# A change to a kernel

A Trainium2 kernel in raw Bass for eight cores. Each change is traced through the code before it is run; then its result is given, and at the end why.

## The inputs

From the reference program:

~~~python
kernel_name = 'mk_sandwich_d2_jaxref_1024_851b07'
~~~

The reference program's inputs, by name, type and shape, before any split over the cores:

~~~text
L0_attn_x: float32 [16, 2048, 1024]
L0_attn_wq_w: float32 [1024, 1024]
L0_attn_wq_b: float32 [1024]
L0_attn_wk_w: float32 [1024, 1024]
L0_attn_wk_b: float32 [1024]
L0_attn_wv_w: float32 [1024, 1024]
L0_attn_wv_b: float32 [1024]
L0_attn_wo_w: float32 [1024, 1024]
L0_attn_wo_b: float32 [1024]
L0_ffn_W_r: float32 [1024, 1024]
L0_ffn_W_k: float32 [1024, 1024]
L0_ffn_W_v: float32 [1024, 1024]
L0_ffn_mu_r: float32 [1024]
L0_ffn_mu_k: float32 [1024]
L1_attn_Wqkv: float32 [3072, 1024]
L1_attn_Wout: float32 [1024, 1024]
L1_ffn_w_gate: int32 [3072, 1024]
L1_ffn_w_up: int32 [3072, 1024]
L1_ffn_w_down: int32 [1024, 3072]
~~~

## The kernel

This version passes the check below. Parts that the changes do not touch are left out, as marked.

~~~python
import numpy as np
import ml_dtypes
from contextlib import ExitStack
import concourse.bass as bass
import concourse.mybir as mybir
from concourse.bass_utils import run_bass_kernel_spmd
F32 = mybir.dt.float32
BF16 = mybir.dt.bfloat16
I32 = mybir.dt.int32
ALU = mybir.AluOpType
AF = mybir.ActivationFunctionType
AX = mybir.AxisListType.X
NCORES = 8
D = 1024
# ... lines 15 to 17 left out
NSTRIPE = TOK // STRIPE
TPS = 4
NCH = D // 128
# ... lines 21 to 39 left out
class Stream:
# ... lines 41 to 49 left out
        self.s_xn, self.s_T = new("xn"), new("dma_transposed")
        self.s_mvo, self.s_lno = new("out_mean_var"), new("out_params")
        self.s_ap = new("out_added")
# ... lines 53 to 79 left out
    def leave(self, e, me):
        e.drain().then_inc(self.s_end[me], 1)
class Flow:
    def __init__(self, nc, stack, tag, st, cd, x_in, x_out, k, eps_out=EPS):
        self.tag, self.cd, self.k, self.st = tag, cd, k, st
        self.x_in, self.x_out, self.eps_out = x_in, x_out, eps_out
        self.N0 = 4 * NSTRIPE * k
        self.ident = st.ident
        self.sems = Sems(nc, stack, tag)
        self.s_T, self.s_lno, self.s_ap = st.s_T, st.s_lno, st.s_ap
# ... lines 90 to 99 left out
    def sp_x(self, e, n):
        st, g = self.st, self.N0 + n
        if g >= 4:
            e.wait_ge(st.s_xn, g - st.NXL + 1)
        b = g - 4 * NSTRIPE
        if b >= 0:
            e.wait_ge(st.s_st[b % st.NXT], 16 * (b // st.NXT + 1))
        e.dma_start(st.xbuf(g), self.rows(n)).then_inc(st.xsem(g)[0], 16)
    def dve_stats_in(self, e, n):
        st, g = self.st, self.N0 + n
        q, x = g % 4, st.xbuf(g)
        loaded, count = st.xsem(g)
        e.wait_ge(loaded, count)
        for hh in range(2):
            e.bn_stats(st.sti[:, q * 12 + hh * 6:q * 12 + hh * 6 + 6],
                       x[:, hh * 512:hh * 512 + 512])
        if g >= 4:
            e.wait_ge(st.s_lni, g - 3)
        e.drain()
        e.bn_aggr(st.mvi[:, 2 * q:2 * q + 2],
                  st.sti[:, q * 12:q * 12 + 12]).then_inc(st.s_mvi, 1)
    def pool_params(self, e, mv, rs, nb, q, eps):
        st = self.st
        e.tensor_scalar(st.ve, mv[:, 2 * q + 1:2 * q + 2], eps, None,
                        ALU.add).then_inc(st.s_pp, 1)
# ... lines 125 to 129 left out
        return e.tensor_scalar(nb[:, q:q + 1], mv[:, 2 * q:2 * q + 1],
                               rs[:, q:q + 1], -1.0, ALU.mult, ALU.mult)
    def pool_params_in(self, e, n):
        st, g = self.st, self.N0 + n
        e.wait_ge(st.s_mvi, g + 1)
        if g >= 4:
            e.wait_ge(st.s_xn, g - 3)
        self.pool_params(e, st.mvi, st.rsi, st.nbi, g % 4, EPS).then_inc(st.s_lni, 1)
    def act_xn(self, e, n):
        st, g = self.st, self.N0 + n
        q = g % 4
        e.wait_ge(st.s_lni, g + 1)
        if n >= 4:
            e.wait_ge(st.s_T, 16 * (self.tr_x(n - 4) + 1))
        e.activation(st.xn[g % st.NXN], st.xbuf(g), AF.Identity,
                     bias=st.nbi[:, q:q + 1],
                     scale=st.rsi[:, q:q + 1]).then_inc(st.s_xn, 1)
# ... lines 147 to 150 left out
    def sp_tr(self, e, i, dst, src):
        if i >= 1:
            e.wait_ge(self.s_T, 16 * i)
        e.dma_start_transpose(dst, src).then_inc(self.s_T, 16)
    def sp_tr_x(self, e, n):
        st, g = self.st, self.N0 + n
        e.wait_ge(st.s_xn, g + 1)
        if n % 4 == 0:
            self.sp_wait_xnT(e, n // 4)
        self.sp_tr(e, self.tr_x(n), self.x_cols(n), st.xn[g % st.NXN])
    def sp_x_again(self, e, n):
        st, g = self.st, self.N0 + n
        r = g % st.NXT
        if g >= st.NXT:
            e.wait_ge(st.s_st[r], 16 * (g // st.NXT))
        else:
            e.wait_ge(st.s_xn, g + 3)
        e.dma_start(st.xt[r], self.rows(n)).then_inc(st.s_xt[r], 16)
    def dve_stats_out(self, e, n, half, src):
        q = n % 4
        e.bn_stats(self.st.sto[:, q * 12 + half * 6:q * 12 + half * 6 + 6], src)
    def dve_aggr_out(self, e, n):
        st, g = self.st, self.N0 + n
# ... lines 174 to 176 left out
        e.drain()
        e.bn_aggr(st.mvo[:, 2 * q:2 * q + 2],
                  st.sto[:, q * 12:q * 12 + 12]).then_inc(st.s_mvo, 1)
    def pool_params_out(self, e, n):
        st, g = self.st, self.N0 + n
        e.wait_ge(st.s_mvo, g + 1)
        self.pool_params(e, st.mvo, st.rso, st.nbo, g % 4,
                         self.eps_out).then_inc(st.s_lno, 1)
    def dve_add(self, e, n, halves):
        st, g = self.st, self.N0 + n
# ... lines 187 to 189 left out
        e.tensor_scalar(xt, xt, st.nbo[:, q:q + 1], None, ALU.add)
        e.drain()
        for half in range(2):
            h = xt[:, half * 512:half * 512 + 512]
            e.scalar_tensor_tensor(h, halves[half], st.rso[:, q:q + 1], h,
                                   ALU.mult, ALU.add).then_inc(st.s_ap, 1)
    def act_norm(self, e, n):
        g, o = self.N0 + n, self.outb[n % 2]
        q = g % 4
        e.wait_ge(self.s_lno, g + 1)
        e.activation(o, o, AF.Identity, bias=self.nbo[:, q:q + 1],
                     scale=self.rso[:, q:q + 1]).then_inc(self.s_nrm, 1)
    def dve_final(self, e, n):
        st, g = self.st, self.N0 + n
        xt = st.xt[g % st.NXT]
        e.wait_ge(st.s_xt[g % st.NXT], 16 * (g // st.NXT + 1))
        e.wait_ge(self.s_nrm, n + 1)
        e.tensor_tensor(xt, xt, self.outb[n % 2], ALU.add).then_inc(st.s_ap, 2)
    def pool_store(self, e, n):
        st, g = self.st, self.N0 + n
        r = g % st.NXT
        e.wait_ge(st.s_ap, 2 * g + 2)
        e.dma_start(self.rows_out(n), st.xt[r]).then_inc(st.s_st[r], 16)
    def dve_norm_out(self, e, n):
        g, o = self.N0 + n, self.outb[n % 2]
        q = g % 4
        e.wait_ge(self.s_lno, g + 1)
        e.tensor_scalar(o, o, self.rso[:, q:q + 1], self.nbo[:, q:q + 1],
                        ALU.mult, ALU.add).then_inc(self.s_nrm, 1)
    def pool_final(self, e, n):
        st, g = self.st, self.N0 + n
        xt = st.xt[g % st.NXT]
        e.wait_ge(st.s_xt[g % st.NXT], 16 * (g // st.NXT + 1))
        e.wait_ge(self.s_nrm, n + 1)
        e.tensor_tensor(xt, xt, self.outb[n % 2], ALU.add).then_inc(st.s_ap, 2)
    def rows_out(self, n):
        return self.x_out[n * 128:(n + 1) * 128, :]
    @staticmethod
    def pool_load(e, sbuf, dram, cols, sem):
        e.dma_start(sbuf, dram.rearrange("(c p) h -> p c h", p=128)[:, :, cols]
                    ).then_inc(sem, 16)
class L0Attn(Flow):
    def __init__(self, nc, stack, sb, ps, st, cd, x_in, x_out, k):
        P = "p1"
        self.wq = sb(P + "_wq", [128, NCH * D], BF16)
        self.wk = sb(P + "_wk", [128, NCH * D], BF16)
        self.wv = sb(P + "_wv", [128, NCH * D], BF16)
        self.wo = sb(P + "_wo", [128, NCH * D], BF16)
        self.bq = sb(P + "_bq", [128, NCH], F32)
        self.bk = sb(P + "_bk", [128, NCH], F32)
        self.bvb = sb(P + "_bvb", [128, D], BF16)
        self.bob = sb(P + "_bob", [128, D], BF16)
        self.mask4 = sb(P + "_mask4", [128, 512], BF16)
        super().__init__(nc, stack, P, st, cd, x_in, x_out, k)
        self.xnT = sb(P + "_xnT", [128, NCH * 512], BF16)
        self.qf = sb(P + "_qf", [128, NCH * 512], BF16)
        self.kf = sb(P + "_kf", [128, TPS * D], BF16)
        self.vst = sb(P + "_vst", [128, TPS * D], BF16)
        self.ktm = sb(P + "_ktm", [128, TPS * D], BF16)
        self.sT = [sb(P + f"_sT{i}", [128, 2048], BF16) for i in range(2)]
        self.stb = [sb(P + f"_stb{i}", [128, 512], BF16) for i in range(2)]
        self.ofm = [sb(P + f"_ofm{i}", [128, D], BF16) for i in range(2)]
        self.outb = [sb(P + f"_out{i}", [128, D], F32) for i in range(2)]
        self.pj = [ps(P + f"_pj{i}", [128, 512], F32) for i in range(5)]
# ... lines 254 to 261 stand in the diff
        self.s_smm, self.s_msk = n("scores"), n("masked")
        self.s_omm, self.s_dmm = n("omm"), n("state_mm")
        self.s_scp, self.s_oev = n("state_bf16"), n("ofm")
        self.s_wmm, self.s_wf, self.s_nrm = n("wmm"), n("wf"), n("out_normed")
        self.ring = []
    def tr_k(self, s, t):
        return 4 + 8 * s + t
    def tr_x(self, n):
        return n if n < 4 else 8 * (n // 4) + n % 4
# ... lines 271 to 274 left out
    def sp_wait_xnT(self, e, u):
        if u >= 1:
            e.wait_ge(self.s_vmm, 8 * u)
    def sp_tr_k(self, e, s, t):
        e.wait_ge(self.s_kf, 8 * s + 8)
        if s >= 1:
            e.wait_ge(self.s_dmm, 4 * s)
        self.sp_tr(e, self.tr_k(s, t),
                   self.ktm[:, t * D:(t + 1) * D].rearrange(
                       "p (c w) -> p c w", c=NCH),
# ... lines 285 to 297 stand in the diff
            self.sp_x(e, n + 5)
            if s >= 1:
                self.sp_x_again(e, n - 1)
            for t in range(TPS):
# ... lines 302 to 312 stand in the diff
                (self.wv, "l0a_wvT"), (self.wo, "l0a_woT"))[i // 2]
        cols = slice((i % 2) * 512, (i % 2) * 512 + 512)
        self.pool_load(e, w.rearrange("p (c h) -> p c h", c=NCH)[:, :, cols],
                       self.cd[d], cols, self.s_w[i])
    def pool(self, e):
        e.memset(self.st.mhalf, -0.5)
        self.pool_weight(e, 0)
        self.pool_weight(e, 1)
        for t in range(TPS):
            self.pool_params_in(e, t)
        for i in range(2, 6):
            self.pool_weight(e, i)
        e.dma_start(self.bvb, self.cd["l0a_bvb"]).then_inc(self.s_bb[0], 16)
        self.pool_weight(e, 6)
        self.pool_weight(e, 7)
        e.dma_start(self.bob, self.cd["l0a_bob"]).then_inc(self.s_bb[1], 16)
        for s in range(NSTRIPE):
            n = 4 * s
            if s >= 1:
                self.pool_params_out(e, n - 1)
                self.pool_store(e, n - 2)
            for t in range(TPS):
                self.pool_params_in(e, n + 4 + t)
            if 1 <= s <= 6:
                self.next.pool_weight(e, s - 1)
            if s >= 1:
                self.pool_store(e, n - 1)
            self.pool_params_out(e, n)
            self.pool_params_out(e, n + 1)
            self.pool_store(e, n)
            self.pool_params_out(e, n + 2)
            self.pool_store(e, n + 1)
        n = 4 * NSTRIPE
        self.pool_params_out(e, n - 1)
        self.pool_store(e, n - 2)
        self.pool_store(e, n - 1)
    def take(self, e):
        g = len(self.ring)
        if g >= 5:
            sem, value = self.ring[g - 5]
            e.wait_ge(sem, value)
        return self.pj[g % 5]
    def pe_feat(self, e, s, co, w, sem, rel):
        bank = self.take(e)
        for c in range(NCH):
            ins = e.matmul(bank, w[:, c * D + co * 128:c * D + co * 128 + 128],
                           self.xnT[:, c * 512:(c + 1) * 512],
                           start=(c == 0), stop=(c == NCH - 1))
        ins.then_inc(sem, 1)
        self.ring.append((rel, 8 * s + co + 1))
    def pe_v(self, e, s, k):
        t, eh = k // 2, k % 2
        if s == 0 and k < 2:
            e.wait_ge(self.s_w[4 + eh], 16)
        bank = self.take(e)
        for c in range(NCH):
            ins = e.matmul(bank, self.xnT[:, c * 512 + t * 128:c * 512 + t * 128 + 128],
                           self.wv[:, c * D + eh * 512:c * D + eh * 512 + 512],
                           start=(c == 0), stop=(c == NCH - 1))
        ins.then_inc(self.s_vmm, 1)
        self.ring.append((self.s_vf, 8 * s + k + 1))
# ... lines 374 to 393 left out
    def pe_values(self, e, n):
# ... lines 395 to 413 left out
        e.wait_ge(self.s_T, 16 * (self.tr_k(n // 4, t) + 1))
# ... lines 415 to 441 left out
    def pe_w(self, e, n):
        for eh in range(2):
            if n == 0:
                e.wait_ge(self.s_w[6 + eh], 16)
            bank = self.take(e)
            e.wait_ge(self.s_oev, 2 * n + 2)
            for c in range(NCH):
                ins = e.matmul(bank, self.ofm[n % 2][:, c * 128:(c + 1) * 128],
# ... lines 450 to 453 left out
    def pe(self, e):
        for s in range(NSTRIPE):
            n = 4 * s
            e.wait_ge(self.s_T, 16 * (self.tr_x(n + 3) + 1))
            for co in range(NCH):
                if s == 0 and co % 4 == 0:
                    e.wait_ge(self.s_w[co // 4], 16)
                if s >= 1 and co == 2:
                    self.pe_w(e, n - 1)
                self.pe_feat(e, s, co, self.wk, self.s_kmm, self.s_kf)
            for co in range(NCH):
                if s == 0 and co % 4 == 0:
                    e.wait_ge(self.s_w[2 + co // 4], 16)
                self.pe_feat(e, s, co, self.wq, self.s_qmm, self.s_qf)
            for k in range(4):
                self.pe_v(e, s, k)
            self.pe_scores(e, n)
            self.pe_v(e, s, 4)
            self.pe_v(e, s, 5)
            self.pe_scores(e, n + 1)
            self.pe_values(e, n)
            self.pe_v(e, s, 6)
            self.pe_v(e, s, 7)
# ... lines 477 to 485 left out
    def group_bank(self, s, kind, k):
# ... lines 487 to 489 left out
        elif kind == "q":
            g = first + 8 + w + k
        elif kind == "v":
            g = first + w + (16, 16, 16, 16, 20, 20, 24, 24)[k] + k
        elif kind == "s":
# ... lines 495 to 498 left out
            if t == 3:
                g = 46 + 48 * s + (2 if s + 1 < NSTRIPE else 0) + eh
            else:
                g = first + w + (36, 42, 44)[t] + eh
        return self.pj[g % 5]
    def act_k(self, e, s, co):
        e.wait_ge(self.s_kmm, 8 * s + co + 1)
# ... lines 506 to 520 stand in the diff
    def act_state(self, e, n):
        e.wait_ge(self.s_dmm, n + 1)
        e.activation(self.stb[n % 2], self.pst, AF.Copy).then_inc(self.s_scp, 1)
    def act_o(self, e, n):
        for half in range(2):
            e.wait_ge(self.s_omm, 2 * n + half + 1)
            if n >= 2 and half == 0:
# ... lines 528 to 530 left out
    def act(self, e):
        for t in range(TPS):
            self.act_xn(e, t)
        for s in range(NSTRIPE):
            n = 4 * s
            for co in range(NCH):
                self.act_k(e, s, co)
                if s >= 1 and co == 1:
                    self.act_norm(e, n - 2)
                if s >= 1 and co == 6:
                    self.act_norm(e, n - 1)
            for co in range(NCH):
                self.act_q(e, s, co)
                if co % 2 == 1:
                    self.act_xn(e, n + 4 + co // 2)
            for t in range(TPS):
                self.act_state(e, n + t)
                self.act_o(e, n + t)
                if t >= 2:
                    self.act_norm(e, n + t - 2)
        self.act_norm(e, 4 * NSTRIPE - 2)
        self.act_norm(e, 4 * NSTRIPE - 1)
    def dve_v(self, e, s, k):
        t, eh = k // 2, k % 2
        e.wait_ge(self.s_vmm, 8 * s + k + 1)
        if s == 0 and k == 0:
            e.wait_ge(self.s_bb[0], 16)
        e.tensor_tensor(self.vst[:, t * D + eh * 512:t * D + eh * 512 + 512],
                        self.group_bank(s, "v", k),
                        self.bvb[:, eh * 512:eh * 512 + 512],
                        ALU.add).then_inc(self.s_vf, 1)
# ... lines 562 to 569 stand in the diff
    def dve_w(self, e, n):
        o = self.outb[n % 2]
        if n == 0:
            e.wait_ge(self.s_bb[1], 16)
        e.drain()
        for eh in range(2):
            h = slice(eh * 512, eh * 512 + 512)
            e.wait_ge(self.s_wmm, 2 * n + eh + 1)
            e.tensor_tensor(o[:, h], self.group_bank(n // 4, "w", 2 * (n % 4) + eh),
                            self.bob[:, h], ALU.add).then_inc(self.s_wf, 1)
        e.drain()
        for eh in range(2):
            self.dve_stats_out(e, n, eh, o[:, eh * 512:eh * 512 + 512])
# ... lines 583 to 586 left out
    def dve(self, e):
        for t in range(TPS):
            self.dve_stats_in(e, t)
        for s in range(NSTRIPE):
            n = 4 * s
            if s >= 1:
                self.dve_w(e, n - 1)
                self.dve_final(e, n - 2)
            for t in range(TPS):
                self.dve_stats_in(e, n + 4 + t)
            if s >= 1:
                self.dve_final(e, n - 1)
# ... lines 599 to 610 left out
            self.dve_final(e, n)
            self.dve_w(e, n + 2)
            self.dve_final(e, n + 1)
        self.dve_w(e, 4 * NSTRIPE - 1)
        self.dve_final(e, 4 * NSTRIPE - 2)
        self.dve_final(e, 4 * NSTRIPE - 1)
class L0Ffn(Flow):
    W, OFF = 528, 16
    def __init__(self, nc, stack, sb, ps, st, cd, x_in, x_out, k):
        P = "p2"
        self.wr = sb(P + "_wr", [128, NCH * D], BF16)
        self.wk = sb(P + "_wk", [128, NCH * D], BF16)
        self.wv = sb(P + "_wv", [128, NCH * D], BF16)
        self.mur = sb(P + "_mur", [128, NCH], F32)
# ... lines 625 to 631 stand in the diff
        self.krelu = [sb(P + f"_krelu{i}", [128, 512], F32) for i in range(2)]
        self.kact = sb(P + "_kact", [128, NCH * 512], BF16)
# ... lines 634 to 645 stand in the diff
    @staticmethod
    def tr_x(n):
        return 64 + n
    def own_cols(self, n):
        o = self.OFF + (n % 4) * 128
# ... lines 651 to 675 stand in the diff
                (self.wv, "l0f_wvT"))[i // 2]
# ... lines 677 to 767 stand in the diff
        if i >= 2:
# ... lines 769 to 794 stand in the diff
        if u % (NSTRIPE // 2) == 0:
            e.drain()
            if u == 0:
                self.st.wait_ended(e, "dve", self.k)
            e.memset(self.x3(u)[:, :, o:o + 1], 0.0).then_inc(self.s_carry, 1)
        else:
            e.drain()
# ... lines 802 to 873 stand in the diff
        self.W3 = 3 * D
        self.wqkv = sb(P + "_wqkv", [128, NCH * self.W3], BF16)
        self.wout = sb(P + "_wout", [128, NCH * D], BF16)
        self.cosT = sb(P + "_cos", [128, SEQLEN], BF16)
        self.ssT = sb(P + "_ss", [128, SEQLEN], BF16)
        self.cmask = sb(P + "_cmask", [128, 128], BF16)
        super().__init__(nc, stack, P, st, cd, x_in, x_out, k)
# ... lines 881 to 885 left out
        self.v1 = [sb(P + f"_v{i}", [128, TPS * H * 65], BF16) for i in range(2)]
# ... lines 887 to 893 left out
        self.pj = [ps(P + f"_pj{i}", [128, 512], F32) for i in range(4)]
# ... lines 895 to 898 left out
        self.s_w = [n(f"w{i}") for i in range(8)]
# ... lines 900 to 907 left out
    @staticmethod
# ... lines 909 to 912 left out
    def g_k(self, u, co):
        return self.dense_start(u - 1) + 8 + (4 if u >= 2 else 0) + co
    def g_v(self, u, t, eh):
        k = 2 * t + eh
        if u == 0:
            return 16 + k
        return self.dense_start(u - 1) + 16 + (4 if u >= 2 else 0) + k + (
            4 if k >= 4 else 0)
# ... lines 921 to 931 left out
    @staticmethod
    def tr_start(s):
        return 104 if s == 0 else 110 + 8 * (s - 1) - (4 if s == NSTRIPE else 0)
    def tr_x(self, n):
        u, t = n // 4, n % 4
        if u < 2:
            return 96 + n
        return self.tr_start(u - 2) + (2 if u >= 3 else 0) + t
# ... lines 940 to 948 left out
    def sp_wait_xnT(self, e, u):
        if u >= 2:
            e.wait_ge(self.s_mm, self.g_v(u - 2, 3, 1) + 1)
    def sp_tr_o(self, e, s, t):
# ... lines 953 to 956 left out
        elif s >= 1:
# ... lines 958 to 961 left out
    def sp_swap(self, e, u, r):
        i = 4 * u + r
        e.wait_ge(self.s_ev, (self.g_q(u, 4 * r + 3) if r < 2 else
                              self.g_k(u, 4 * r - 5)) + 1)
# ... lines 966 to 971 left out
    def sp(self, e):
        self.st.wait_ended(e, "sp", self.k)
        e.dma_start(self.cmask, self.cd["l1cmask"]).then_inc(self.s_tab[2], 16)
        self.sp_x(e, 4)
        self.sp_x(e, 5)
        for n in range(4, 8):
            self.sp_tr_x(e, n)
            if n < 6:
                self.sp_x(e, n + 2)
# ... lines 981 to 984 left out
        for s in range(NSTRIPE):
            more, nxt = s + 2 <= NSTRIPE, s + 1 < NSTRIPE
            n = 4 * s + 8
            if more:
                self.sp_x(e, n)
                self.sp_x(e, n + 1)
            if s >= 1:
                self.sp_tr_o(e, s - 1, 2)
                self.sp_tr_o(e, s - 1, 3)
                self.sp_x_again(e, 4 * s - 2)
                self.sp_x_again(e, 4 * s - 1)
            if nxt:
                self.sp_swap(e, s + 1, 0)
            if more:
                self.sp_tr_x(e, n)
                self.sp_x(e, n + 2)
                self.sp_tr_x(e, n + 1)
                self.sp_x(e, n + 3)
                self.sp_tr_x(e, n + 2)
            if nxt:
                self.sp_swap(e, s + 1, 1)
            if more:
                self.sp_tr_x(e, n + 3)
            if nxt:
# ... lines 1009 to 1011 left out
            self.sp_x_again(e, 4 * s)
            self.sp_x_again(e, 4 * s + 1)
            if nxt:
# ... lines 1015 to 1018 left out
        self.sp_x_again(e, 4 * last + 2)
        self.sp_x_again(e, 4 * last + 3)
    def pool_weight(self, e, i):
# ... lines 1022 to 1024 left out
        self.pool_load(e, w.rearrange("p (c h) -> p c h", c=NCH)[:, :, cols],
                       self.cd[d], cols, self.s_w[i])
    def pool_tables(self, e):
        e.dma_start(self.cosT, self.cd["l1cos"]).then_inc(self.s_tab[0], 16)
        e.dma_start(self.ssT, self.cd["l1sin"]).then_inc(self.s_tab[1], 16)
    def pool_out(self, e, n):
        self.pool_params_out(e, n)
        self.pool_store(e, n)
    def pool(self, e):
        for n in range(4, 8):
            self.pool_params_in(e, n)
# ... lines 1036 to 1038 left out
        for s in range(NSTRIPE):
# ... lines 1040 to 1045 left out
            if s == NSTRIPE - 1:
                e.wait_ge(self.s_mm, self.g_v(s, 3, 1) + 1)
# ... lines 1048 to 1054 left out
    def pe_bank(self, e, g):
        if g >= 4:
            e.wait_ge(self.s_ev, g - 3)
        return self.pj[g % 4]
    def pe_qk(self, e, u, co, woff, g):
        if u == 0 and co % 4 == 0:
            e.wait_ge(self.s_w[(woff + co * 128) // 512], 16)
        bank = self.pe_bank(e, g)
# ... lines 1063 to 1068 left out
    def pe_v(self, e, u, t, eh):
        if u == 0 and t == 0:
            e.wait_ge(self.s_w[4 + eh], 16)
        bank = self.pe_bank(e, self.g_v(u, t, eh))
        for c in range(NCH):
            o = c * self.W3 + 2 * D + eh * 512
            ins = e.matmul(bank,
                           self.xnT[u % 2][:, c * 512 + t * 128:c * 512 + t * 128 + 128],
                           self.wqkv[:, o:o + 512],
                           start=(c == 0), stop=(c == NCH - 1))
        ins.then_inc(self.s_mm, 1)
    def pe_w(self, e, s, t, eh):
        if s == 0 and t == 0:
            e.wait_ge(self.s_w[6 + eh], 16)
        if eh == 0:
            e.wait_ge(self.s_T, 16 * (self.tr_o(s, t) + 1))
        bank = self.pe_bank(e, self.g_w(s, t, eh))
# ... lines 1086 to 1127 left out
    def pe_values(self, e, i):
# ... lines 1129 to 1131 left out
        if p == 0:
            e.wait_ge(self.s_ev, self.g_v(s, 2 * b + 1, 1) + 1)
# ... lines 1134 to 1153 left out
    def pe(self, e):
        self.prev.pe_psum_read(e)
        e.wait_ge(self.s_T, 16 * (self.tr_x(3) + 1))
        for co in range(NCH):
            self.pe_qk(e, 0, co, 0, self.g_q(0, co))
        for co in range(NCH):
# ... lines 1160 to 1163 left out
        for s in range(NSTRIPE):
            nxt = s + 1 < NSTRIPE
            for j in range(16):
# ... lines 1167 to 1172 left out
                if j < 4 and nxt:
                    if j == 0:
                        e.wait_ge(self.s_T, 16 * (self.tr_x(4 * s + 7) + 1))
# ... lines 1176 to 1217 left out
    def act_w(self, e, s, t, eh):
        g, n = self.g_w(s, t, eh), 4 * s + t
        e.wait_ge(self.s_mm, g + 1)
        if n >= 2 and eh == 0:
            e.wait_ge(self.s_ap, 2 * (self.N0 + n) - 2)
        e.activation(self.outb[n % 2][:, eh * 512:eh * 512 + 512],
                     self.pj[g % 4], AF.Copy).then_inc(self.s_ev, 1)
# ... lines 1225 to 1229 left out
    def act_exp(self, e, i):
# ... lines 1231 to 1234 left out
        for hi in range(2):
            for qt, (c0, c1) in enumerate(((0, 128), (128, 384))):
                ins = e.activation(
                    self.prob[i % 2][:, hi * 384 + c0:hi * 384 + c1],
                    self.psc[:, hi * 512 + c0:hi * 512 + c1], AF.Exp,
                    bias=self.nmx[:, m + 2 * qt + hi:m + 2 * qt + hi + 1])
        ins.then_inc(self.s_exp, 1)
    def act(self, e):
        self.st.wait_ended(e, "act", self.k)
        for co in range(NCH):
# ... lines 1245 to 1247 left out
        for co in range(NCH):
# ... lines 1249 to 1252 left out
        for s in range(NSTRIPE):
            nxt = s + 1 < NSTRIPE
# ... lines 1255 to 1283 left out
    def dve_rope(self, e, u, r):
# ... lines 1285 to 1302 left out
        e.drain()
        e.tensor_tensor(dst, dst, swp, ALU.add).then_inc(self.s_rot, 1)
# ... lines 1305 to 1314 left out
    def dve_norm(self, e, i):
# ... lines 1316 to 1318 left out
        if s >= 1 and p == 0:
            e.wait_ge(self.s_T, 16 * (self.tr_o(s - 1, 2 * b + 1) + 1))
# ... lines 1321 to 1324 left out
        e.drain()
        e.tensor_tensor(
# ... lines 1327 to 1329 left out
            ALU.mult).then_inc(self.s_on, 1)
    def dve_stats(self, e, n):
        s, t = n // 4, n % 4
        for eh in range(2):
# ... lines 1334 to 1336 left out
    def dve_out(self, e, n):
        self.dve_add(e, n, [self.outb[n % 2][:, h * 512:h * 512 + 512]
                            for h in range(2)])
    def dve(self, e):
# ... lines 1341 to 1349 left out
        for s in range(NSTRIPE):
            nxt, more = s + 1 < NSTRIPE, s + 2 <= NSTRIPE
# ... lines 1352 to 1379 left out
class L1Ffn(Flow):
    def __init__(self, nc, stack, sb, ps, st, cd, x_in, x_out, k):
        P = "p4"
# ... lines 1383 to 1403 left out
    def tr_x(n):
        return 152 + n if n < 4 else 160 + n
# ... lines 1406 to 1423 left out
    def pool_w_in(self, e, b):
        for w, d, sem in ((self.wg[b], "l1f_wgT", self.s_wg[b]),
                          (self.wu[b], "l1f_wuT", self.s_wu[b])):
            self.pool_load(e, w.rearrange("p (c h) -> p c h", c=NCH),
                           self.cd[d], slice(b * 768, b * 768 + 768), sem)
# ... lines 1429 to 1459 left out
    def dve(self, e):
        self.st.wait_ended(e, "dve", self.k)
        for s in range(NSTRIPE):
            for hc in range(self.NHC):
# ... lines 1464 to 1468 left out
                e.tensor_tensor(self.hact[hc],
                                self.pg[(2 * hc + 1) % 4],
                                self.silu[hc % 2], ALU.mult).then_inc(self.s_ha, 1)
# ... lines 1472 to 1481 left out
    def pe(self, e):
        self.prev.pe_psum_read(e)
        for s in range(NSTRIPE):
            e.wait_ge(self.s_T, 16 * (self.tr_x(4 * s + 3) + 1))
            for hc in range(self.NHC):
# ... lines 1487 to 1490 left out
                for w, sem, rel, bank in (
# ... lines 1492 to 1500 left out
                    ins.then_inc(sem, 1)
            for t in range(TPS):
                for eh in range(2):
                    g = 8 * s + 2 * t + eh
                    if g >= 3:
                        e.wait_ge(self.s_ap, 2 * self.N0 + g - 2)
# ... lines 1507 to 1606 left out
def build_program():
    nc = bass.Bass("TRN2", target_bir_lowering=False)
    stack = ExitStack()
    cd = {}
    for name in sorted(W_SHAPES):
        shp, dt = W_SHAPES[name]
        cd[name] = nc.dram_tensor(name, shp, dt, kind="ExternalInput").ap()
# ... lines 1614 to 1649 left out
    with nc.Block() as blk:
# ... lines 1651 to 1672 left out
        def _(e):
            e.dma_start(st.ident, cd["ident"]).then_inc(st.s_ident, 16)
# ... lines 1675 to 1692 left out
~~~

## The check

Each version is built for the chip and then run in the instruction-level simulator with its race detector on. The run must end, and the outputs must be finite and agree with the reference within bounds. A version can fail by a data race, a semaphore race, a deadlock, NaN or inf, wrong values, a read of memory that it has not written, or a refusal by the build. The simulator fills memory that was never written with NaN and refuses most reads of bytes that still belong to an earlier tile.

## Change 1, to the kernel above

~~~diff
--- before.py
+++ after.py
@@ -254,8 +254,7 @@
         self.po = [ps(P + f"_po{i}", [128, 512], F32) for i in range(2)]
         self.pst = ps(P + "_pst", [128, 512], F32)
         n = self.sems.new
-        self.s_b = [n("bias_k"), n("bias_q"), n("mask")]
-        self.s_bb = [n("bias_v"), n("bias_o")]
+        self.s_b, self.s_bb = n("bias"), [n("bias_v"), n("bias_o")]
         self.s_w = [n(f"w{i}") for i in range(8)]
         self.s_kmm, self.s_qmm, self.s_vmm = n("kmm"), n("qmm"), n("vmm")
         self.s_kf, self.s_qf, self.s_vf = n("kf"), n("qf"), n("vf")
@@ -285,13 +284,17 @@
                    self.kf[:, t * D:(t + 1) * D])
     def sp(self, e):
         cd = self.cd
-        for t in range(TPS):
+        for t in range(2):
             self.sp_x(e, t)
-        e.dma_start(self.bk, cd["l0a_bk"]).then_inc(self.s_b[0], 16)
-        e.dma_start(self.bq, cd["l0a_bq"]).then_inc(self.s_b[1], 16)
-        e.dma_start(self.mask4, cd["l0mask4"]).then_inc(self.s_b[2], 16)
+        e.dma_start(self.bk, cd["l0a_bk"]).then_inc(self.s_b, 16)
+        e.wait_ge(self.s_b, 16)
+        e.dma_start(self.bq, cd["l0a_bq"]).then_inc(self.s_b, 16)
+        e.wait_ge(self.s_b, 32)
+        e.dma_start(self.mask4, cd["l0mask4"]).then_inc(self.s_b, 16)
         for t in range(TPS):
             self.sp_tr_x(e, t)
+            if t < 2:
+                self.sp_x(e, t + 2)
         for s in range(NSTRIPE):
             n = 4 * s
             self.sp_x(e, n + 4)
@@ -302,11 +305,10 @@
                 self.sp_tr_k(e, s, t)
             self.sp_x(e, n + 6)
             self.sp_x(e, n + 7)
-            self.sp_x_again(e, n)
-            self.sp_x_again(e, n + 1)
             for t in range(TPS):
                 self.sp_tr_x(e, n + 4 + t)
-            self.sp_x_again(e, n + 2)
+                if t < 3:
+                    self.sp_x_again(e, n + t)
         self.sp_x_again(e, 4 * NSTRIPE - 1)
     def pool_weight(self, e, i):
         w, d = ((self.wk, "l0a_wkT"), (self.wq, "l0a_wqT"),
@@ -506,15 +508,13 @@
         if s >= 1 and co == 0:
             e.wait_ge(self.s_T, 16 * (self.tr_k(s - 1, 3) + 1))
         if s == 0 and co == 0:
-            e.wait_ge(self.s_b[0], 16)
+            e.wait_ge(self.s_b, 48)
         e.activation(
             self.kf.rearrange("p (t c w) -> p t c w", t=TPS, c=NCH)[:, :, co, :],
             self.group_bank(s, "k", co).rearrange("p (t w) -> p t w", t=TPS),
             AF.Identity, bias=self.bk[:, co:co + 1]).then_inc(self.s_kf, 1)
     def act_q(self, e, s, co):
         e.wait_ge(self.s_qmm, 8 * s + co + 1)
-        if s == 0 and co == 0:
-            e.wait_ge(self.s_b[1], 16)
         e.activation(self.qf[:, co * 512:(co + 1) * 512],
                      self.group_bank(s, "q", co), AF.Identity,
                      bias=self.bq[:, co:co + 1]).then_inc(self.s_qf, 1)
@@ -562,8 +562,6 @@
     def dve_mask(self, e, n):
         for q in range(4):
             e.wait_ge(self.s_smm, 4 * n + q + 1)
-            if n == 0 and q == 0:
-                e.wait_ge(self.s_b[2], 16)
             e.tensor_tensor(self.sT[n % 2][:, q * 512:(q + 1) * 512],
                             self.group_bank(n // 4, "s", 4 * (n % 4) + q),
                             self.mask4, ALU.mult).then_inc(self.s_msk, 1)
@@ -625,7 +623,7 @@
         self.muk = sb(P + "_muk", [128, NCH], F32)
         super().__init__(nc, stack, P, st, cd, x_in, x_out, k)
         self.xnT = [sb(P + f"_xnT{i}", [128, NCH * self.W], BF16) for i in range(2)]
-        self.xr = sb(P + "_xr", [128, NCH * 512], BF16)
+        self.xr = [sb(P + f"_xr{i}", [128, NCH * 512], BF16) for i in range(2)]
         self.xk = sb(P + "_xk", [128, NCH * 512], BF16)
         self.dT = sb(P + "_d", [128, NCH * 512], BF16)
         self.rsig = [sb(P + f"_rsig{i}", [128, D], F32) for i in range(2)]
@@ -634,12 +632,12 @@
         self.outb = [sb(P + f"_out{i}", [128, D], F32) for i in range(2)]
         self.pj = [ps(P + f"_pj{i}", [128, 512], F32) for i in range(8)]
         n = self.sems.new
-        self.s_mu = n("mu")
+        self.s_mu = [n("mu_r"), n("mu_k")]
         self.s_w = [n(f"w{i}") for i in range(6)]
         self.s_carry = n("carry")
         self.s_xk, self.s_xr = n("xk"), n("xr")
         self.s_kmm, self.s_rmm, self.s_vmm = n("kmm"), n("rmm"), n("vmm")
-        self.s_krel, self.s_ksq = n("krelu"), n("kact")
+        self.s_d, self.s_krel, self.s_ksq = n("d"), n("krelu"), n("kact")
         self.s_rs, self.s_out, self.s_nrm = n("r"), n("out"), n("out_normed")
     def x3(self, u):
         return self.xnT[u % 2].rearrange("p (c w) -> p c w", c=NCH)
@@ -651,25 +649,37 @@
         return self.x3(n // 4)[:, :, o:o + 128]
     def sp_wait_xnT(self, e, u):
         if u >= 2:
-            e.wait_ge(self.s_xr, u - 1)
+            e.wait_ge(self.s_xr, 8 * (u - 1))
+            e.wait_ge(self.s_xk, 8 * (u - 1))
             e.wait_ge(self.s_carry, u)
     def sp(self, e):
         self.st.wait_ended(e, "sp", self.k)
-        e.dma_start(self.mur, self.cd["l0f_mur"]).then_inc(self.s_mu, 16)
-        e.wait_ge(self.s_mu, 16)
-        e.dma_start(self.muk, self.cd["l0f_muk"]).then_inc(self.s_mu, 16)
+        e.dma_start(self.mur, self.cd["l0f_mur"]).then_inc(self.s_mu[0], 16)
+        e.dma_start(self.muk, self.cd["l0f_muk"]).then_inc(self.s_mu[1], 16)
         self.sp_x(e, 4)
         self.sp_x(e, 5)
+        for t in range(TPS):
+            self.sp_tr_x(e, 4 + t)
+            self.sp_x(e, 6 + t)
         for s in range(NSTRIPE):
             n = 4 * s
-            for t in range(TPS):
-                self.sp_tr_x(e, n + 4 + t)
-                if t < 2:
-                    self.sp_x(e, n + 6 + t)
-                elif s + 1 < NSTRIPE:
-                    self.sp_x(e, n + 6 + t)
-                if t >= 1:
-                    self.sp_x_again(e, n + t - 1)
+            more = s + 2 <= NSTRIPE
+            if more:
+                self.sp_tr_x(e, n + 8)
+                self.sp_x(e, n + 10)
+            self.sp_x_again(e, n)
+            if more:
+                self.sp_tr_x(e, n + 9)
+                self.sp_x(e, n + 11)
+            self.sp_x_again(e, n + 1)
+            if more:
+                self.sp_tr_x(e, n + 10)
+                if s + 3 <= NSTRIPE:
+                    self.sp_x(e, n + 12)
+                self.sp_tr_x(e, n + 11)
+                if s + 3 <= NSTRIPE:
+                    self.sp_x(e, n + 13)
+            self.sp_x_again(e, n + 2)
             self.sp_x_again(e, n + 3)
     def pool_weight(self, e, i):
         w, d = ((self.wk, "l0f_wkT"), (self.wr, "l0f_wrT"),
@@ -677,91 +687,119 @@
         cols = slice((i % 2) * 512, (i % 2) * 512 + 512)
         self.pool_load(e, w.rearrange("p (c h) -> p c h", c=NCH)[:, :, cols],
                        self.cd[d], cols, self.s_w[i])
-    def pool_square(self, e, s, co):
-        i = 8 * s + co
-        e.wait_ge(self.s_krel, i + 1)
-        if s >= 1 and co == 0:
-            e.wait_ge(self.s_vmm, 8 * s)
-        k = self.krelu[i % 2]
-        e.tensor_tensor(self.kact[:, co * 512:(co + 1) * 512], k, k,
-                        ALU.mult).then_inc(self.s_ksq, 1)
+    def pool_out(self, e, n):
+        self.pool_final(e, n)
+        self.pool_store(e, n)
     def pool(self, e):
         self.st.wait_ended(e, "pool", self.k)
-        for s in range(NSTRIPE):
-            for co in range(NCH):
-                if co in (1, 2, 5, 6):
-                    self.pool_params_in(e, 4 * s + 4 + (1, 2, 5, 6).index(co))
-                self.pool_square(e, s, co)
-                if s >= 1 and co == 0:
-                    self.pool_store(e, 4 * s - 1)
-            for t in range(TPS):
-                self.pool_params_out(e, 4 * s + t)
-                if t >= 1:
-                    self.pool_store(e, 4 * s + t - 1)
+        for t in range(TPS):
+            self.pool_params_in(e, 4 + t)
+        for s in range(NSTRIPE):
+            n, more = 4 * s, s + 2 <= NSTRIPE
+            if more:
+                self.pool_params_in(e, n + 8)
+            if s >= 1:
+                self.pool_params_out(e, n - 1)
+                self.pool_out(e, n - 2)
+            if more:
+                self.pool_params_in(e, n + 9)
+            if s >= 1:
+                self.pool_out(e, n - 1)
+            if more:
+                self.pool_params_in(e, n + 10)
+                self.pool_params_in(e, n + 11)
             if s < 6:
                 self.next.pool_weight(e, s)
             elif s == 6:
                 self.next.pool_tables(e)
-        self.pool_store(e, 4 * NSTRIPE - 1)
+            self.pool_params_out(e, n)
+            self.pool_params_out(e, n + 1)
+            self.pool_out(e, n)
+            self.pool_params_out(e, n + 2)
+            self.pool_out(e, n + 1)
+        n = 4 * NSTRIPE
+        self.pool_params_out(e, n - 1)
+        self.pool_out(e, n - 2)
+        self.pool_out(e, n - 1)
+    @staticmethod
+    def g_r(s, t, eh):
+        return 24 * s + (6 + 4 * t if t else 0) + eh
     @staticmethod
     def g_k(s, co):
-        return 24 * s + co
-    @staticmethod
-    def g_r(s, t, eh):
-        return 24 * s + 8 + 4 * t + eh
+        return 24 * s + 2 + co
     @staticmethod
     def g_v(s, t, eh):
-        return 24 * s + 10 + 4 * t + eh
+        return 24 * s + (12 + 4 * t if t < 3 else 22) + eh
     def pe_bank(self, e, g):
         if g >= 8:
             s, k = (g - 8) // 24, (g - 8) % 24
-            if k < 8:
-                e.wait_ge(self.s_krel, 8 * s + k + 1)
+            if 2 <= k < 10:
+                e.wait_ge(self.s_krel, 8 * s + k - 1)
             else:
-                t, w = (k - 8) // 4, (k - 8) % 4
-                e.wait_ge(self.s_rs if w < 2 else self.s_out,
-                          8 * s + 2 * t + w % 2 + 1)
+                sem, t = {0: (self.s_rs, 0), 5: (self.s_rs, 1), 6: (self.s_out, 0),
+                          7: (self.s_rs, 2), 8: (self.s_out, 1), 9: (self.s_rs, 3),
+                          10: (self.s_out, 2), 11: (self.s_out, 3)}[k // 2]
+                e.wait_ge(sem, 8 * s + 2 * t + k % 2 + 1)
         return self.pj[g % 8]
     def pe_psum_read(self, e):
         e.wait_ge(self.s_out, 8 * NSTRIPE)
         e.wait_ge(self.s_rs, 8 * NSTRIPE)
+    def pe_r(self, e, s, t):
+        for eh in range(2):
+            if s == 0 and t == 0:
+                e.wait_ge(self.s_w[2 + eh], 16)
+            bank = self.pe_bank(e, self.g_r(s, t, eh))
+            for c in range(NCH):
+                if t == 0 and eh == 0 and (s == 0 or c == 0):
+                    e.wait_ge(self.s_xr, 8 * s + (c + 1 if s == 0 else 8))
+                ins = e.matmul(
+                    bank, self.xr[s % 2][:, c * 512 + t * 128:c * 512 + t * 128 + 128],
+                    self.wr[:, c * D + eh * 512:c * D + eh * 512 + 512],
+                    start=(c == 0), stop=(c == NCH - 1))
+            ins.then_inc(self.s_rmm, 1)
+    def pe_k(self, e, s, co):
+        if s == 0 and co % 4 == 0:
+            e.wait_ge(self.s_w[co // 4], 16)
+        bank = self.pe_bank(e, self.g_k(s, co))
+        for c in range(NCH):
+            if co == 0 and (s == 0 or c == 0):
+                e.wait_ge(self.s_xk, 8 * s + (c + 1 if s == 0 else 8))
+            ins = e.matmul(bank, self.wk[:, c * D + co * 128:c * D + co * 128 + 128],
+                           self.xk[:, c * 512:(c + 1) * 512],
+                           start=(c == 0), stop=(c == NCH - 1))
+        ins.then_inc(self.s_kmm, 1)
+    def pe_v(self, e, s, t):
+        for eh in range(2):
+            if s == 0 and t == 0:
+                e.wait_ge(self.s_w[4 + eh], 16)
+            bank = self.pe_bank(e, self.g_v(s, t, eh))
+            for c in range(NCH):
+                if t == 0 and eh == 0:
+                    e.wait_ge(self.s_ksq, 8 * s + c + 1)
+                ins = e.matmul(
+                    bank, self.kact[:, c * 512 + t * 128:c * 512 + t * 128 + 128],
+                    self.wv[:, c * D + eh * 512:c * D + eh * 512 + 512],
+                    start=(c == 0), stop=(c == NCH - 1))
+            ins.then_inc(self.s_vmm, 1)
     def pe(self, e):
         self.prev.pe_psum_read(e)
         for s in range(NSTRIPE):
-            e.wait_ge(self.s_xk, s + 1)
+            self.pe_r(e, s, 0)
             for co in range(NCH):
-                if s == 0 and co % 4 == 0:
-                    e.wait_ge(self.s_w[co // 4], 16)
-                bank = self.pe_bank(e, self.g_k(s, co))
-                for c in range(NCH):
-                    ins = e.matmul(bank, self.wk[:, c * D + co * 128:c * D + co * 128 + 128],
-                                   self.xk[:, c * 512:(c + 1) * 512],
-                                   start=(c == 0), stop=(c == NCH - 1))
-                ins.then_inc(self.s_kmm, 1)
-            e.wait_ge(self.s_xr, s + 1)
-            for t in range(TPS):
-                for eh in range(2):
-                    if s == 0 and t == 0:
-                        e.wait_ge(self.s_w[2 + eh], 16)
-                    bank = self.pe_bank(e, self.g_r(s, t, eh))
-                    for c in range(NCH):
-                        ins = e.matmul(
-                            bank, self.xr[:, c * 512 + t * 128:c * 512 + t * 128 + 128],
-                            self.wr[:, c * D + eh * 512:c * D + eh * 512 + 512],
-                            start=(c == 0), stop=(c == NCH - 1))
-                    ins.then_inc(self.s_rmm, 1)
-                for eh in range(2):
-                    if s == 0 and t == 0:
-                        e.wait_ge(self.s_w[4 + eh], 16)
-                    bank = self.pe_bank(e, self.g_v(s, t, eh))
-                    for c in range(NCH):
-                        if t == 0 and eh == 0:
-                            e.wait_ge(self.s_ksq, 8 * s + c + 1)
-                        ins = e.matmul(
-                            bank, self.kact[:, c * 512 + t * 128:c * 512 + t * 128 + 128],
-                            self.wv[:, c * D + eh * 512:c * D + eh * 512 + 512],
-                            start=(c == 0), stop=(c == NCH - 1))
-                    ins.then_inc(self.s_vmm, 1)
+                self.pe_k(e, s, co)
+            for t in range(1, TPS):
+                self.pe_r(e, s, t)
+                self.pe_v(e, s, t - 1)
+            self.pe_v(e, s, TPS - 1)
+    def act_r(self, e, s, t):
+        n = 4 * s + t
+        for eh in range(2):
+            e.wait_ge(self.s_rmm, 2 * n + eh + 1)
+            if n >= 2:
+                e.wait_ge(self.s_out, 2 * n - 3 + eh)
+            e.activation(self.rsig[n % 2][:, eh * 512:eh * 512 + 512],
+                         self.pj[self.g_r(s, t, eh) % 8],
+                         AF.Sigmoid).then_inc(self.s_rs, 1)
     def act_relu(self, e, s, co):
         i = 8 * s + co
         e.wait_ge(self.s_kmm, i + 1)
@@ -769,26 +807,41 @@
             e.wait_ge(self.s_ksq, i - 1)
         e.activation(self.krelu[i % 2], self.pj[self.g_k(s, co) % 8],
                      AF.Relu).then_inc(self.s_krel, 1)
+    def act_square(self, e, s, co):
+        i = 8 * s + co
+        e.wait_ge(self.s_krel, i + 1)
+        if s >= 1 and co == 0:
+            e.wait_ge(self.s_vmm, 8 * s)
+        e.activation(self.kact[:, co * 512:(co + 1) * 512], self.krelu[i % 2],
+                     AF.Square).then_inc(self.s_ksq, 1)
     def act(self, e):
         self.st.wait_ended(e, "act", self.k)
-        for s in range(NSTRIPE):
+        for t in range(TPS):
+            self.act_xn(e, 4 + t)
+        for s in range(NSTRIPE):
+            n, more = 4 * s, s + 2 <= NSTRIPE
+            self.act_r(e, s, 0)
+            if s >= 1:
+                self.act_norm(e, n - 2)
             for co in range(NCH):
                 self.act_relu(e, s, co)
-                if s >= 1 and co == 0:
-                    self.act_norm(e, 4 * s - 1)
-                if co in (1, 2, 5, 6):
-                    self.act_xn(e, 4 * s + 4 + (1, 2, 5, 6).index(co))
-            for t in range(TPS):
-                n = 4 * s + t
-                for eh in range(2):
-                    e.wait_ge(self.s_rmm, 2 * n + eh + 1)
-                    if n >= 2:
-                        e.wait_ge(self.s_out, 2 * n - 3 + eh)
-                    e.activation(self.rsig[n % 2][:, eh * 512:eh * 512 + 512],
-                                 self.pj[self.g_r(s, t, eh) % 8],
-                                 AF.Sigmoid).then_inc(self.s_rs, 1)
-                if t >= 1:
+                if co >= 1:
+                    self.act_square(e, s, co - 1)
+                if s >= 1 and co == 2:
                     self.act_norm(e, n - 1)
+                if more and co in (1, 4):
+                    self.act_xn(e, n + 8 + co // 4)
+            self.act_square(e, s, NCH - 1)
+            if more:
+                self.act_xn(e, n + 10)
+            self.act_r(e, s, 1)
+            if more:
+                self.act_xn(e, n + 11)
+            self.act_r(e, s, 2)
+            self.act_norm(e, n)
+            self.act_r(e, s, 3)
+            self.act_norm(e, n + 1)
+        self.act_norm(e, 4 * NSTRIPE - 2)
         self.act_norm(e, 4 * NSTRIPE - 1)
     def dve_carry(self, e, u):
         o = self.OFF - 1
@@ -802,72 +855,87 @@
             e.tensor_copy(self.x3(u)[:, :, o:o + 1],
                           self.x3(u - 1)[:, :, o + 512:o + 513]).then_inc(
                               self.s_carry, 1)
-    def dve_mix_k(self, e, u, c0, c1):
+    def dve_d(self, e, u, c0, c1):
         if c0 == 0:
             e.wait_ge(self.s_T, 16 * (self.tr_x(4 * u + 3) + 1))
             if u >= 1:
-                e.wait_ge(self.s_kmm, 8 * u)
+                e.wait_ge(self.s_xk, 8 * u)
+                e.wait_ge(self.s_carry, u + 1)
         x = self.x3(u)
-        d = self.dT.rearrange("p (c w) -> p c w", c=NCH)
-        e.drain()
-        e.tensor_tensor(d[:, c0:c1, :], x[:, c0:c1, self.OFF:self.OFF + 512],
-                        x[:, c0:c1, self.OFF - 1:self.OFF + 511], ALU.subtract)
-        e.drain()
+        e.tensor_tensor(
+            self.dT.rearrange("p (c w) -> p c w", c=NCH)[:, c0:c1, :],
+            x[:, c0:c1, self.OFF:self.OFF + 512],
+            x[:, c0:c1, self.OFF - 1:self.OFF + 511],
+            ALU.subtract).then_inc(self.s_d, c1 - c0)
+    def dve_mix_r(self, e, u, c0, c1):
+        x = self.x3(u)
+        e.wait_ge(self.s_d, 8 * u + c1)
+        if u >= 2:
+            e.wait_ge(self.s_rmm, 8 * (u - 1))
         for c in range(c0, c1):
-            ins = e.scalar_tensor_tensor(
-                self.xk[:, c * 512:(c + 1) * 512], d[:, c, :],
+            e.scalar_tensor_tensor(
+                self.xr[u % 2][:, c * 512:(c + 1) * 512],
+                self.dT[:, c * 512:(c + 1) * 512],
+                self.mur[:, c:c + 1], x[:, c, self.OFF - 1:self.OFF + 511],
+                ALU.mult, ALU.add).then_inc(self.s_xr, 1)
+    def dve_mix_k(self, e, u, c0, c1):
+        x = self.x3(u)
+        if u >= 1:
+            e.wait_ge(self.s_kmm, 8 * u)
+        for c in range(c0, c1):
+            e.scalar_tensor_tensor(
+                self.xk[:, c * 512:(c + 1) * 512],
+                self.dT[:, c * 512:(c + 1) * 512],
                 self.muk[:, c:c + 1], x[:, c, self.OFF - 1:self.OFF + 511],
-                ALU.mult, ALU.add)
-        if c1 == NCH:
-            ins.then_inc(self.s_xk, 1)
-    def dve_mix_r(self, e, u):
-        x = self.x3(u)
-        d = self.dT.rearrange("p (c w) -> p c w", c=NCH)
-        if u >= 1:
-            e.wait_ge(self.s_rmm, 8 * u)
-        for c in range(NCH):
-            ins = e.scalar_tensor_tensor(
-                self.xr[:, c * 512:(c + 1) * 512], d[:, c, :],
-                self.mur[:, c:c + 1], x[:, c, self.OFF - 1:self.OFF + 511],
-                ALU.mult, ALU.add)
-        ins.then_inc(self.s_xr, 1)
+                ALU.mult, ALU.add).then_inc(self.s_xk, 1)
     def dve_out(self, e, n):
         s, t = n // 4, n % 4
         o = self.outb[n % 2]
-        e.drain()
+        if n >= 2:
+            e.wait_ge(self.s_ap, 2 * (self.N0 + n) - 2)
         for eh in range(2):
             h = slice(eh * 512, eh * 512 + 512)
             e.wait_ge(self.s_vmm, 2 * n + eh + 1)
             e.wait_ge(self.s_rs, 2 * n + eh + 1)
             e.tensor_tensor(o[:, h], self.pj[self.g_v(s, t, eh) % 8],
                             self.rsig[n % 2][:, h], ALU.mult).then_inc(self.s_out, 1)
-            e.drain()
-            self.dve_stats_out(e, n, eh, o[:, h])
+        for eh in range(2):
+            e.wait_ge(self.s_out, 2 * n + eh + 1)
+            self.dve_stats_out(e, n, eh, o[:, eh * 512:eh * 512 + 512])
         self.dve_aggr_out(e, n)
     def dve(self, e):
         self.dve_carry(e, 0)
-        e.wait_ge(self.s_mu, 32)
+        e.wait_ge(self.s_mu[0], 16)
+        for c in range(0, NCH, 2):
+            self.dve_d(e, 0, c, c + 2)
+            self.dve_mix_r(e, 0, c, c + 2)
+        self.dve_stats_in(e, 4)
+        e.wait_ge(self.s_mu[1], 16)
         self.dve_mix_k(e, 0, 0, NCH)
-        for s in range(NSTRIPE):
-            nxt = s + 1 < NSTRIPE
-            if s >= 1:
-                self.dve_final(e, 4 * s - 1)
-            self.dve_stats_in(e, 4 * s + 4)
-            self.dve_stats_in(e, 4 * s + 5)
-            self.dve_mix_r(e, s)
-            self.dve_stats_in(e, 4 * s + 6)
-            self.dve_stats_in(e, 4 * s + 7)
-            for t in range(TPS):
-                n = 4 * s + t
-                self.dve_out(e, n)
-                if nxt and t == 0:
-                    self.dve_carry(e, s + 1)
-                    self.dve_mix_k(e, s + 1, 0, 2)
-                if nxt and t in (1, 2):
-                    self.dve_mix_k(e, s + 1, 3 * t - 1, 3 * t + 2)
-                if t >= 1:
-                    self.dve_final(e, n - 1)
-        self.dve_final(e, 4 * NSTRIPE - 1)
+        self.dve_stats_in(e, 5)
+        self.dve_carry(e, 1)
+        self.dve_stats_in(e, 6)
+        self.dve_stats_in(e, 7)
+        for s in range(NSTRIPE):
+            nxt, more, n = s + 1 < NSTRIPE, s + 2 <= NSTRIPE, 4 * s
+            if more:
+                self.dve_stats_in(e, n + 8)
+            if nxt:
+                self.dve_d(e, s + 1, 0, NCH)
+                self.dve_mix_r(e, s + 1, 0, 4)
+            if more:
+                self.dve_stats_in(e, n + 9)
+            if nxt:
+                self.dve_mix_r(e, s + 1, 4, NCH)
+            if s + 2 < NSTRIPE:
+                self.dve_carry(e, s + 2)
+            if more:
+                self.dve_stats_in(e, n + 10)
+                self.dve_stats_in(e, n + 11)
+            for t, c in enumerate((0, 4, 6, 8)):
+                if nxt and t < 3:
+                    self.dve_mix_k(e, s + 1, c, (4, 6, 8)[t])
+                self.dve_out(e, n + t)
 class L1Attn(Flow):
     def __init__(self, nc, stack, sb, ps, st, cd, x_in, x_out, k):
         P = "p3"
~~~

### Trace

1. Hunks in order.
- L0Attn semaphores: three bias semaphores become one, `s_b`.
- L0Attn `sp`: chained bias loads; x loads 2 and 3 and `sp_x_again` are moved. `act_k` waits for 48; the waits in `act_q` and `dve_mask` go.
- L0Ffn buffers: `xr` doubles (+8 KiB); `s_mu` splits; `s_d` is new.
- L0Ffn `sp`: transposes run one stripe ahead, and `sp_wait_xnT` has new counts.
- Pool: squaring leaves, and `pool_final` arrives.
- PE: order and `g_r`, `g_k`, `g_v`, `pe_bank` change.
- ACT: squaring is added, and `act_xn` and `act_norm` are reordered.
- DVE: `dve_d`, `dve_mix_r`, `dve_mix_k`, `dve_out` and the main loop change.

2. `s_b`: the loads reach 16, 32 and 48, with SP waiting at 16 and 32, so each threshold has one meaning. Can DVE read `mask4` too early? `act_k(0,0)` waits for 48. Scores need feature data that ACT produces after that wait, and `dve_mask` waits for `s_smm`. The removed waits are covered transitively, and `bq` is covered by ACT's own earlier wait.

3. L0Attn x loads: 0, 1, then 2 after transpose 0 and 3 after transpose 1. For g < 4 `sp_x` has no wait on `s_xn`, and ACT can make xn 0 and 1 from tiles 0 and 1. No cycle. `sp_x_again(n+t)` still precedes the next stripe's `sp_x_again(n-1)`, so slot order is kept.

4. L0Ffn transposes: 4..7 first, then n+8..n+11 for s = 0..6, giving 8..35. Loads: 4, 5, 6..9, then 10..13 at s=0, 30..33 at s=5, 34 and 35 at s=6. Both lists are complete and in index order, from `tr_x` 68 to 99. At u=8 `sp_wait_xnT` asks `s_xr` and `s_xk` for 56 and `s_carry` for 8. Stripes 0..6 give 56, and carries 0..7 give 8. Reachable.

5. PSUM groups per stripe: r0 at 0–1, k at 2–9, r1 10–11, v0 12–13, r2 14–15, v1 16–17, r3 18–19, v2 20–21, v3 22–23. PE issues exactly that order. In `pe_bank`, k//2 = 0, 5, 7, 9 select `s_rs` with t 0..3, and 6, 8, 10, 11 select `s_out` with t 0..3. For k=2 the wait is 8s+1, which is relu 0. Each wait names the evacuation of the group eight back, so the banks close.

6. Progress at s=0: x 10 follows transpose 8, which needs `act_xn(8)`, issued after relu 1. Relu needs only `s_kmm` from `xk(0)`, and DVE makes that before its loop. x 11 follows transpose 9 and `sp_x_again(0)`, whose store belongs to the ended phase. `sp_x_again(2)` waits for store 0, which Pool issues in the same stripe. At s=1, x 15 follows `sp_x_again(4)`, waiting for store 2; Pool does `pool_out(2)` before `params_in(14)`. At s=7 the lookahead is guarded by `more` or `nxt` on every queue. No cycle appears.

7. Pool operands: `pool_final` reads `xt` and `outb`, both SBUF, so it is legal there. It waits for `s_xt` and `s_nrm`. `dve_out` now waits `s_ap >= 2*(N0+n)-2`, the final of tile n-2, before rewriting `outb[n % 2]`. The old DVE drains at stats are replaced by `s_out` waits. `act_square` waits for its own relu through `s_krel`, and relu i waits `s_ksq >= i-1` for the slot.

8. DVE same-engine edges, middle trip u=1: `dve_d` waits `s_xk >= 8`, behind all earlier mixes on that FIFO, and `s_carry >= 2`, the carry into column 15. `mix_r` waits `s_d` at 12 then 16; `s_d` reaches 16 in one step of 8. `mix_r` for u >= 2 waits `s_rmm >= 8(u-1)`, right for two `xr` buffers. `mix_k` waits `s_kmm >= 8u`. These close.

9. First trip u=0: `dve_carry(e, 0)` drains, waits for the phase end, then issues `e.memset(self.x3(u)[:, :, o:o + 1], 0.0).then_inc(self.s_carry, 1)` with o = 15. Next come `e.wait_ge(self.s_mu[0], 16)` and `dve_d(e, 0, 0, 2)`, which reads `x[:, c0:c1, self.OFF - 1:self.OFF + 511]`: columns 15..526, chunks 0 and 1. What orders this read behind the memset of column 15? The `s_carry` wait sits under `if u >= 1:`, so u=0 skips it.

10. Other candidates for that edge: `s_mu[0]` is raised by the `mur` load from SP, with no link to the memset. `s_T >= 16*68` counts transposes issued by L0Attn, before the carry. The removed `dve_mix_k` opened with `e.drain()`; `dve_d` has none. The drain in `dve_carry` stands before the memset.

11. Does DVE program order suffice? The Trainium skill's VectorE page says the automatic pipeline flush does not make a same-engine read-after-write safe, with stale reads measured between two consecutive operations. The waits between them hold the queue only on unrelated events. So write and read of column 15 are unordered, and this holds on every schedule. `dve_d` for chunks 2..7 has the same gap in form.

12. Space: `xr` adds 8,192 bytes per partition, but placement and stream buffers are in omitted lines, so no total can be formed.

13. Ranking: the unordered memset and subtract at the start of L0Ffn is certain in code and is met before any later effect. Synchronization elsewhere closes. A build refusal over space is possible but unsupported. The forecast is a data race in SBUF on `xnT[0]`, column 15.

Verdict before the run: it fails with a data race (chance of passing: 17 in 100).

### Result

The version failed with a data race.

~~~text
RaceCondition: Single-core race (core 0)
READ(p2_xnT0_89) without proper synchronization with prior op WRITE(p2_xnT0_89) which is DVE instruction #493, but this READ is only synchronized with DVE instructions through #492.
Prior Instruction I-22451 : DVE Memset out=[dt.bfloat16@p2_xnT0_89_set+15:[[4224, 128], [528, 8]]] mode=Const constant=0  update:S[p2_carry]++1
Current Instruction I-22454 : DVE TensorTensor out=[dt.bfloat16@p2_d_94_set:[[4096, 128], [1, 1024]]] in=[dt.bfloat16@p2_xnT0_89_set+16:[[4224, 128], [528, 2], [1, 512]], dt.bfloat16@p2_xnT0_89_set+15:[[4224, 128], [528, 2], [1, 512]]] op=AluOpType.subtract  update:S[p2_d]+=2
~~~

## Trying a fix

Steps 9 to 11 found this fault. Instruction #493, I-22451, is the Memset of `p2_xnT0_89` column 15 that raises `p2_carry`; I-22454 is the first `dve_d` subtract reading from +15, ordered only through #492. The u=0 call needs the carry wait.

~~~diff
--- before.py
+++ after.py
@@ -859,7 +859,7 @@
         if c0 == 0:
             e.wait_ge(self.s_T, 16 * (self.tr_x(4 * u + 3) + 1))
+            e.wait_ge(self.s_carry, u + 1)
             if u >= 1:
                 e.wait_ge(self.s_xk, 8 * u)
-                e.wait_ge(self.s_carry, u + 1)
         x = self.x3(u)
         e.tensor_tensor(
~~~

At u=0 the wait asks for 1, which the memset ahead of it on the DVE queue supplies, so it cannot deadlock. It also covers chunks 2 to 7 and the mixes that read column 15. Carry 1 is issued after this wait, so its increment is ordered. Later trips wait for the same counts as before. The remaining risk is a later fault hidden by the first, in the left-out lines or in buffer placement after `xr` doubled. Chance of passing: 79 in 100.

The patched version passed the check.

The pass confirms that the `s_carry` wait closes the race and that behind it hid no second fault that the check can see; the patched version was not run on a chip. The patch cures the fault. At u = 0 the subtract waits for the memset whose column it reads. From u = 1 on the same two waits stand in the other order with their counts unchanged, so nothing of the change is given up. The printed lines show no other place to mend.

## Why change 1 failed

The rule comes from the Trainium skill's VectorE page: queue order alone does not make a same-engine read-after-write safe, and stale reads were measured on trn2.

The kernel before the change had the same carry memset, but `dve_mix_k` ran `e.drain()` between it and the subtract. The change dropped that drain, and the `s_carry` wait that took its place skipped u = 0.

A chip is exposed to that hazard, but the unrelated waits may delay the read enough to hide it; no run on a chip is shown here.

The trace in hindsight. The trace's forecast was right, and by the true cause. Steps 9 and 10 decided it: they found that u = 0 skips the `s_carry` wait and that no other wait covers column 15.

Step 11 is wrong to add that "`dve_d` for chunks 2..7 has the same gap in form": the `s_carry` wait is missing there too, but the order is not. Before `dve_d(e, 0, 2, 4)`, `dve_mix_r(e, 0, 0, 2)` waits `s_d` for 2, raised by a subtract behind the memset. The patched version needs its wait only at `c0 == 0`.

Step 6 is false in "guarded by `more` or `nxt` on every queue": `dve_carry(e, s + 2)` is guarded by `s + 2 < NSTRIPE`. Its store numbers also rest on `NXT`, which is left out.

The patched version has the same buffers, so its pass settles the doubt over space in steps 12 and 13.

To carry over. When a change removes a drain between a VectorE write and a VectorE read of the same bytes and puts a semaphore wait in its place, check that the wait, or another that orders the pair, runs on every trip. A guard such as `if u >= 1:` skips the first.
